# A change to a kernel

A Trainium2 kernel in Tile for eight cores. Each change is traced through the code before it is run; then its result is given, and at the end why.

## The inputs

From the reference program:

~~~python
kernel_name = 'mk_metaformer_d1_conv_nchw256_007682'
~~~

The reference program's inputs, by name, type and shape, before any split over the cores:

~~~text
x: bfloat16 [4, 256, 64, 64]
L0_conv_weight: bfloat16 [256, 256, 3, 3]
L0_conv_bias: bfloat16 [256]
L0_conv_offset_w: bfloat16 [18, 256, 3, 3]
L0_conv_offset_b: bfloat16 [18]
L0_ffn_router_w: bfloat16 [8, 256]
L0_ffn_w1: bfloat16 [8, 256, 256]
L0_ffn_b1: bfloat16 [8, 256]
L0_ffn_w2: bfloat16 [8, 256, 256]
L0_ffn_b2: bfloat16 [8, 256]
~~~

## The kernel

This version passes the check below.

~~~python
import numpy as np
import ml_dtypes
import concourse.bass as bass
import concourse.tile as tile
from concourse import mybir
from contextlib import ExitStack
F32 = mybir.dt.float32
F16 = mybir.dt.float16
BF16 = mybir.dt.bfloat16
U16 = mybir.dt.uint16
U32 = mybir.dt.uint32
I32 = mybir.dt.int32
ALU = mybir.AluOpType
ACTF = mybir.ActivationFunctionType
NT = 4
R = 8
WP = 72
E = 8
REACH = 3.0
SP = ()
C = 192
PAD = 512
M = 18 * 576
def input_shard_spec():
    return {"x": (("core_a", "core_b"), None, None, None)}
def V(ap, dims, off=0):
    return bass.AP(ap.tensor, ap.offset + off, [list(ap.ap[0])] + [list(d) for d in dims])
class K:
    def __init__(self, tc, ins, outs, es):
        self.tc, self.nc, self.ins, self.out, self.es = tc, tc.nc, ins, outs[0], es
    def constants(self):
        nc = self.nc
        tab = np.zeros((4, 32, 16, 2, 8), np.float32)
        m, r2, p8 = np.arange(16)[:, None, None], np.arange(2)[None, :, None], np.arange(8)[None, None, :]
        for g in range(4):
            for k in range(9):
                tab[g, k] = (2 * g + r2) + k // 3 - 1 - (m - 4) + 0 * p8
                tab[g, 9 + k] = p8 + 8 * (m % 2) - 4 - m // 2 + k % 3 - 1 + 0 * r2
        cen = (np.eye(256, dtype=np.float32) - 1.0 / 256).reshape(2, 128, 256).transpose(1, 0, 2)
        mk = np.zeros((128, 3), np.float32)
        mk[:, 1] = 1.0
        self.tab_d = nc.inline_tensor(tab.reshape(128, 256).astype(np.float16), "tab")
        self.cen_d = nc.inline_tensor(np.ascontiguousarray(cen).reshape(128, 512).astype(ml_dtypes.bfloat16), "cen")
        self.id16_d = nc.inline_tensor(np.eye(128, dtype=np.float16), "id16")
        self.idb_d = nc.inline_tensor(np.eye(128).astype(ml_dtypes.bfloat16), "idb")
        self.iota_d = nc.inline_tensor(np.tile(np.arange(8, dtype=np.float32), (128, 1)), "iota8")
        p, q = np.arange(128)[:, None], np.arange(128)[None, :]
        g16 = np.concatenate([p < q, np.ones((128, 128)), p % 16 == q % 16, np.tile(q % 16, (128, 1)),
                              np.tile(np.arange(96), (128, 1)), 2 * (p // 16 == np.arange(8))], 1)
        self.g16_d = nc.inline_tensor(g16.astype(np.float16), "g16")
        g32 = np.concatenate([2 * (p + 128 * np.arange(4)), np.tile(C * np.arange(8), (128, 1))], 1)
        self.g32_d = nc.inline_tensor(g32.astype(np.float32), "g32")
        i = np.arange(36)
        base = np.stack([8 * (i // 9) + (i % 9) // 3 - 1, i % 3 - 1], 1).reshape(72)
        tok = np.arange(512)
        rc = np.concatenate([tok // 64, tok % 64])
        p = np.arange(128)[:, None]
        src = np.concatenate([2 * np.arange(32)[None, :] + p // 64, p % 64], 1)
        far = np.concatenate([np.tile(base, (128, 1)), np.tile(rc, (128, 1)), src], 1)
        self.far_d = nc.inline_tensor(far.astype(np.float32), "far")
        self.top_d = nc.inline_tensor(np.tile(np.array([[0, 32]], np.float32), (128, 1)), "top")
        self.mask_d = nc.inline_tensor(mk, "hmask")
    def pools(self):
        tc, es = self.tc, self.es
        self.cst = es.enter_context(tc.sbuf_pool(name="cst", bufs=1))
        self.wk = es.enter_context(tc.sbuf_pool(name="wk", bufs=2))
        self.sp = es.enter_context(tc.sbuf_pool(name="sp", bufs=4))
        self.ps = es.enter_context(tc.psum_pool(name="ps", bufs=1))
        self.pacc = es.enter_context(tc.psum_pool(name="pacc", bufs=1))
        self.dr = es.enter_context(tc.tile_pool(name="dr", bufs=1, space=bass.MemoryType.DRAM))
    def loads(self, early):
        nc, ins, cst = self.nc, self.ins, self.cst
        pid = nc.sync.partition_id()
        half = nc.sync.snap(pid % 2)
        x = ins["x"]
        self.xr = xr = cst.tile([128, 2, 40, 64], BF16, name="xr")
        xv = x.rearrange("b (a p) h w -> p (b a) h w", p=128)
        for lo, n in ((0, 12), (12, 20)):
            nc.sync.dma_start(out=V(xr[:], [[2560, 2], [1, n * 64]], (4 + lo) * 64),
                              in_=xv[:, :, bass.ds(half * 32 + lo, n), :].rearrange("p a r w -> p a (r w)"))
        self.hm = cst.tile([128, 2], F32, name="hm")
        nc.sync.dma_start(out=self.hm[:], in_=self.mask_d[:, bass.ds(half, 2)])
        self.top = early.tile([128, 1], F32, name="top")
        nc.sync.dma_start(out=self.top[:], in_=self.top_d[:, bass.ds(half, 1)])
        self.o32 = early.tile([128, NT, 128], F32, name="o32")
        def halo(lo, at, q=nc.scalar):
            q.dma_start(out=V(xr[:], [[2560, 2], [1, 256]], at * 64),
                                in_=xv[:, :, lo:lo + 4, :].rearrange("p a r w -> p a (r w)"))
        halo(28, 0)
        self.cen = early.tile([128, 2, 256], BF16, name="cen")
        nc.scalar.dma_start(out=self.cen[:], in_=self.cen_d[:, :])
        self.idb = cst.tile([128, 128], BF16, name="idb")
        nc.scalar.dma_start(out=self.idb[:], in_=self.idb_d[:, :])
        self.own = early.tile([18, 256, 9], BF16, name="own")
        nc.scalar.dma_start(out=self.own[:], in_=ins["L0_conv_offset_w"].rearrange("o c a b -> o c (a b)"))
        halo(32, 36, nc.gpsimd)
        self.tab = early.tile([128, 16, 2, 8], F16, name="tab")
        nc.gpsimd.dma_start(out=self.tab[:], in_=self.tab_d[:, :])
        self.id16 = cst.tile([128, 128], F16, name="id16")
        nc.gpsimd.dma_start(out=self.id16[:], in_=self.id16_d[:, :])
        self.obn = cst.tile([1, 2, 9], BF16, name="obn")
        nc.gpsimd.dma_start(out=self.obn[:], in_=ins["L0_conv_offset_b"].rearrange("(u k s) -> u s k", s=2, u=1))
        self.wn = early.tile([128, 2, 256, 9], BF16, name="wn")
        wv = ins["L0_conv_weight"].rearrange("(h o) c a b -> o h c (a b)", o=128)
        for a in range(2):
            nc.gpsimd.dma_start(out=self.wn[:, a], in_=wv[:, a])
        self.onw = cst.tile([128, 128], BF16, name="onw")
        nc.vector.memset(self.onw[:], 1.0 / 256)
        self.one = cst.tile([1, 128], BF16, name="one")
        nc.vector.memset(self.one[:], 1.0)
        self.of = early.tile([128, NT, 2, WP], F16, name="of")
        nc.gpsimd.memset(self.of[:], 0.0)
        self.cT = early.tile([128, 16, 2, WP], F16, name="cT")
        for r2 in range(2):
            nc.gpsimd.tensor_copy(V(self.cT[:], [[144, 16], [8, 9], [1, 8]], r2 * WP), V(self.tab[:], [[16, 16], [0, 9], [1, 8]], r2 * 8))
    def late_loads(self):
        nc, ins, cst = self.nc, self.ins, self.cst
        self.rwn = cst.tile([8, 256], BF16, name="rwn")
        nc.gpsimd.dma_start(out=self.rwn[:], in_=ins["L0_ffn_router_w"][:, :])
        self.b1n = cst.tile([8, 256], BF16, name="b1n")
        nc.gpsimd.dma_start(out=self.b1n[:], in_=ins["L0_ffn_b1"][:, :])
        self.b2n = cst.tile([8, 256], BF16, name="b2n")
        nc.gpsimd.dma_start(out=self.b2n[:], in_=ins["L0_ffn_b2"][:, :])
        self.cbn = cst.tile([2, 128], BF16, name="cbn")
        nc.gpsimd.dma_start(out=self.cbn[:], in_=ins["L0_conv_bias"].rearrange("(a p) -> a p", p=128))
        self.g16 = cst.tile([128, 616], F16, name="g16")
        nc.gpsimd.dma_start(out=self.g16[:], in_=self.g16_d[:, :])
        self.g32 = cst.tile([128, 12], F32, name="g32")
        nc.gpsimd.dma_start(out=self.g32[:], in_=self.g32_d[:, :])
        self.iot = cst.tile([128, 8], F32, name="iot")
        nc.gpsimd.dma_start(out=self.iot[:], in_=self.iota_d[:, :])
        self.w1 = cst.tile([128, E, 2, 256], BF16, name="w1")
        nc.gpsimd.dma_start(out=self.w1[:], in_=ins["L0_ffn_w1"].rearrange("e (a p) f -> p e a f", p=128))
        self.w2 = cst.tile([128, E, 2, 256], BF16, name="w2")
        nc.gpsimd.dma_start(out=self.w2[:], in_=ins["L0_ffn_w2"].rearrange("e (a p) f -> p e a f", p=128))
    def small_weights(self):
        nc, cst, ps, idb = self.nc, self.cst, self.ps, self.idb
        self.owT = owT = cst.tile([128, 9, 2, 32], BF16, name="owT")
        nc.vector.memset(owT[:], 0.0)
        self.obT = cst.tile([1, 32], BF16, name="obT")
        nc.vector.memset(self.obT[:], 0.0)
        nc.vector.tensor_copy(self.obT[:, 0:18], self.obn[:].rearrange("u s k -> u (s k)"))
        pm = ps.tile([128, 18, 18], BF16, name="pm", tag="mi")
        for k in range(9):
            for a in range(2):
                nc.tensor.transpose(pm[:, k * 2 + a, :], V(self.own[:], [[9, 128]], (a * 128) * 9 + k), idb[0:18, 0:18])
        for a in range(2):
            nc.vector.tensor_copy(
                V(owT[:], [[64, 9], [9, 2], [1, 9]], a * 32),
                V(pm[:], [[36, 9], [1, 2], [2, 9]], a * 18))
    def other_weights(self):
        nc, cst, ps, idb = self.nc, self.cst, self.ps, self.idb
        self.rwT = cst.tile([128, 2, 8], BF16, name="rwT")
        self.b1T = cst.tile([128, 2, 8], F32, name="b1T")
        self.b2T = cst.tile([128, 2, 8], F32, name="b2T")
        self.cbT = cst.tile([128, 2], F32, name="cbT")
        pm2 = ps.tile([128, 64], BF16, name="pm2", tag="mi")
        for a in range(2):
            nc.tensor.transpose(pm2[:, a * 8:a * 8 + 8], self.rwn[:, a * 128:(a + 1) * 128], idb[0:8, 0:8])
            nc.tensor.transpose(pm2[:, 16 + a * 8:24 + a * 8], self.b1n[:, a * 128:(a + 1) * 128], idb[0:8, 0:8])
        for a in range(2):
            nc.tensor.transpose(pm2[:, 40 + a * 8:48 + a * 8], self.b2n[:, a * 128:(a + 1) * 128], idb[0:8, 0:8])
        nc.vector.tensor_copy(self.b2T[:], V(pm2[:], [[8, 2], [1, 8]], 40))
        nc.tensor.transpose(pm2[:, 32:34], self.cbn[:], idb[0:2, 0:2])
        nc.vector.tensor_copy(self.rwT[:], V(pm2[:], [[8, 2], [1, 8]]))
        nc.vector.tensor_copy(self.b1T[:], V(pm2[:], [[8, 2], [1, 8]], 16))
        nc.vector.tensor_copy(self.cbT[:], pm2[:, 32:34])
    def conv_weight(self, k):
        nc = self.nc
        if k == 0:
            self.wT = self.cst.tile([128, 9, 2, 256], BF16, name="wT")
        pw = self.ps.tile([128, 2, 256], BF16, name="pw", tag="ph")
        for a in range(2):
            for oh in range(2):
                nc.tensor.transpose(pw[:, a, oh * 128:(oh + 1) * 128],
                                    V(self.wn[:], [[9, 128]], oh * 2304 + a * 128 * 9 + k), self.idb[:])
        nc.scalar.copy(self.wT[:, k], pw[:])
    def rstd(self, pool, pvar, n, eps, masks=()):
        nc = self.nc
        v = pool.tile([128, n], F32, name="v")
        nc.vector.tensor_scalar(v[:], pvar[:], eps, None, op0=ALU.add)
        y = pool.tile([128, n], F32, name="y")
        yi = y[:].bitcast(I32)
        nc.vector.tensor_scalar(yi, v[:].bitcast(I32), 1, None, op0=ALU.logical_shift_right)
        nc.vector.tensor_scalar(yi, yi, -1.0, float(0x5F3759DF), op0=ALU.mult, op1=ALU.add)
        q = pool.tile([128, n], F32, name="q")
        for _ in range(2):
            nc.vector.tensor_tensor(q[:], y[:], y[:], op=ALU.mult)
            nc.vector.scalar_tensor_tensor(q[:], q[:], -0.5, v[:], op0=ALU.mult, op1=ALU.mult)
            nc.vector.scalar_tensor_tensor(y[:], q[:], 1.5, y[:], op0=ALU.add, op1=ALU.mult)
        for lo, msk in masks:
            nc.vector.tensor_scalar(y[:, lo:lo + 2], y[:, lo:lo + 2], msk, None, op0=ALU.mult)
        hl = pool.tile([128, 2, n], BF16, name="hl")
        nc.vector.tensor_copy(hl[:, 0], y[:])
        nc.vector.tensor_tensor(hl[:, 1], y[:], hl[:, 0], op=ALU.subtract)
        return hl
    def spread(self, hl, n, g0, tag):
        nc = self.nc
        prs = self.ps.tile([128, 512], F32, name="prs", tag=tag, bufs=2 if tag == "pp" else 1)
        for g in range(4):
            for p in range(2):
                nc.tensor.matmul(prs[:, g * 128:(g + 1) * 128], V(hl[:], [[0, 128]], p * n + g0 + g), self.idb[:],
                                 start=p == 0, stop=p == 1)
        return prs
    def variance(self, pvar, sq, g0):
        for g in range(4):
            for a in range(2):
                self.nc.tensor.matmul(pvar[:, g0 + g:g0 + g + 1], sq[:, a, g * 128:(g + 1) * 128], self.onw[:, 0:1],
                                      start=a == 0, stop=a == 1)
    def norm_begin(self, ms, early):
        nc, xr, n = self.nc, self.xr, 4 * len(ms)
        if ms[0] == 0:
            self.xn = early.tile([128, 2, 40, 64], F16, name="xn")
            self.xb = early.tile([128, 2, 8, 320], F16, name="xb")
            self.xc = {}
        pvar = None
        for i, m in enumerate(ms):
            sq = self.wk.tile([128, 2, 512], BF16, name="sq")
            if m < 2:
                pxc = self.pacc.tile([128, 2, 512], F32, name="pxc", tag="acc" if m == 0 else "py")
                half = lambda oh: pxc[:, oh]
            else:
                xc = early.tile([128, 2, 512], F16, name="xcs", bufs=3)
            for oh in range(2):
                if m >= 2:
                    ph = self.ps.tile([128, 512], F32, name="pxh", tag="pp", bufs=2)
                    half = lambda oh: ph[:]
                for a in range(2):
                    nc.tensor.matmul(half(oh), self.cen[:, a, oh * 128:(oh + 1) * 128],
                                     V(xr[:], [[1, 512]], a * 2560 + m * 512), start=a == 0, stop=a == 1)
                if m >= 2:
                    nc.scalar.copy(xc[:, oh], ph[:])
            self.xc[m] = pxc if m < 2 else xc
            nc.scalar.activation(sq[:], self.xc[m][:], ACTF.Square)
            if pvar is None:
                pvar = self.ps.tile([128, n], F32, name="pvar", tag="mi")
            self.variance(pvar, sq, 4 * i)
        return pvar
    def norm_rstd(self, ms, pvar, early):
        masks = [(0, self.hm[:, 0:1])] if 0 in ms else [(4 * ms.index(4) + 2, self.hm[:, 1:2])] if 4 in ms else []
        return self.rstd(early, pvar, 4 * len(ms), 1e-6, masks)
    def norm_end(self, ms, hl, early):
        nc, xn, xb, n = self.nc, self.xn, self.xb, 4 * len(ms)
        for i, m in enumerate(ms):
            prs = self.spread(hl, n, 4 * i, "mi" if m % 2 == 0 else "ph")
            if m < 2:
                prc = early.tile([128, 512], F32, name="prc", bufs=2)
                nc.scalar.copy(prc[:], prs[:])
                prs = prc
            nc.vector.tensor_tensor(V(xn[:], [[2560, 2], [1, 512]], m * 512), self.xc[m][:], V(prs[:], [[0, 2], [1, 512]]), op=ALU.mult)
        for m in ms:
            for a in range(2):
                nc.gpsimd.tensor_copy(V(xb[:], [[8, 8], [320, 8], [1, 8]], a * 2560 + m * 64),
                                      V(xn[:], [[64, 8], [8, 8], [1, 8]], a * 2560 + m * 512))
    def offsets(self, t):
        nc, xn = self.nc, self.xn
        po = self.ps.tile([128, 2, 64], F32, name="po", tag="mi")
        terms = [(k, a) for k in (4, 1, 7, 0, 2, 3, 5, 6, 8) for a in range(2)]
        for n, (k, a) in enumerate(terms):
            dy, dx = k // 3 - 1, k % 3 - 1
            c0, c1 = max(0, -dx), 64 - max(0, dx)
            for g in range(4):
                r0 = 4 + 8 * t + 2 * g + dy
                nc.tensor.matmul(V(po[32 * g:32 * g + 32], [[64, 2], [1, c1 - c0]], c0), self.owT[:, k, a, :],
                                 xn[:, a, r0:r0 + 2, c0 + dx:c1 + dx], start=n == 0, stop=False, skip_group_check=True)
        for g in range(4):
            nc.tensor.matmul(V(po[32 * g:32 * g + 32], [[1, 128]]), self.obT[:], self.one[:], start=False, stop=True, skip_group_check=True)
        nc.scalar.copy(V(self.of[:], [[WP, 2], [1, 64]], t * 2 * WP + 4), po[:])
        nc.scalar.copy(self.o32[:, t], V(po[:], [[1, 128]]))
    def hats(self, t, early):
        nc = self.nc
        if t == 0:
            self.hd = self.dr.tile([NT, 16, M], F16, name="hd")
        h = early.tile([128, 16, 2 * WP], F16, name="h", bufs=2)
        nc.vector.tensor_tensor(h[:], V(self.of[:], [[0, 16], [1, 2 * WP]], t * 2 * WP), V(self.cT[:], [[2 * WP, 16], [1, 2 * WP]]), op=ALU.add)
        hi = h[:].bitcast(U16)
        nc.vector.tensor_scalar(hi, hi, 0x7FFF, None, op0=ALU.bitwise_and)
        nc.vector.tensor_scalar(h[:], h[:], 1.0, 1.0, op0=ALU.min, op1=ALU.subtract)
        d = self.hd[t]
        for g in range(4):
            q = (nc.sync, nc.scalar)[g % 2] if t == 0 else nc.gpsimd
            q.dma_start(out=bass.AP(d.tensor, d.offset + 2 * g * WP, [[576, 18], [M, 16], [1, 2 * WP]]), in_=h[32 * g:32 * g + 18])
    def reach_flag(self, early):
        nc = self.nc
        ab = early.tile([128, NT * 128], F32, name="ab")
        nc.vector.tensor_scalar(ab[:].bitcast(I32), self.o32[:].rearrange("p t f -> p (t f)").bitcast(I32), 0x7FFFFFFF, None, op0=ALU.bitwise_and)
        mx = early.tile([128, 1], F32, name="mx1")
        nc.vector.reduce_max(mx[:], ab[:], axis=mybir.AxisListType.X)
        gt = early.tile([128, 1], BF16, name="gt")
        nc.vector.tensor_scalar(gt[:], mx[:], REACH, 256.0, op0=ALU.is_gt, op1=ALU.mult)
        pf = self.ps.tile([1, 1], F32, name="pf", tag="mi")
        nc.tensor.matmul(pf[:], gt[:], self.onw[:, 0:1], start=True, stop=True)
        fi = early.tile([1, 1], I32, name="fi")
        nc.vector.scalar_tensor_tensor(fi[:], V(self.S[0:1], [[1, 1]], 4), 0.0, pf[:], op0=ALU.min, op1=ALU.add)
        return fi
    def far_conv(self, flag):
        nc, tc, ps = self.nc, self.tc, self.ps
        xv = self.ins["x"].rearrange("b (a p) h w -> p (b a) (h w)", p=128)
        flag = nc.values_load(flag[0:1, 0:1], min_val=0, max_val=128)
        od = self.dr.tile([NT * 18, 512], F32, name="od")
        with tc.If(flag > 0), tc.sbuf_pool(name="far", bufs=1) as fp:
            far = fp.tile([128, 1129], F32, name="far")
            nc.gpsimd.dma_start(out=far[:], in_=self.far_d[:, :])
            do = od[:]
            for g in range(4):
                for s in range(2):
                    nc.gpsimd.dma_start(out=bass.AP(do.tensor, do.offset + s * 512 + g * 128, [[1024, 9], [18 * 512, NT], [1, 128]]),
                                        in_=self.o32[32 * g + 9 * s:32 * g + 9 * s + 9])
            xT = fp.tile([128, 32, 256], F16, name="fxT")
            vr = fp.tile([128, 32], F32, name="fvr")
            xf = fp.tile([128, 2, 128], BF16, name="xf")
            sq = fp.tile([128, 256], F32, name="fsq")
            with tc.For_i(0, 32, 1) as b:
                nc.gpsimd.dma_start(out=xf[:], in_=xv[:, :, bass.ds(b * 128, 128)])
                px = ps.tile([128, 256], F32, name="px", tag="ph")
                for a in range(2):
                    nc.tensor.matmul(px[:], xf[:, a, :], self.cen[:, a, :], start=a == 0, stop=a == 1)
                nc.scalar.activation(sq[:], px[:], ACTF.Square)
                nc.vector.reduce_sum(vr[:, bass.ds(b, 1)], sq[:], axis=mybir.AxisListType.X)
                nc.vector.tensor_copy(xT[:, bass.ds(b, 1), :].rearrange("p u c -> p (u c)"), px[:])
            nc.vector.tensor_scalar(vr[:], vr[:], 1.0 / 256, None, op0=ALU.mult)
            hl = self.rstd(fp, vr, 32, 1e-6)
            rs = fp.tile([128, 32], F32, name="frs")
            nc.vector.tensor_tensor(rs[:], hl[:, 0], hl[:, 1], op=ALU.add)
            nc.vector.tensor_tensor(xT[:], xT[:], V(rs[:], [[1, 32], [0, 256]]), op=ALU.mult)
            nc.vector.tensor_scalar(far[:, 72:584], far[:, 72:584], self.top[:], None, op0=ALU.add)
            p = fp.tile([128, 2, 512], F32, name="fp")
            h = [fp.tile([128, 512], F32, name=f"fh{i}") for i in range(2)]
            hx = fp.tile([128, 512], F16, name="fhx")
            S = fp.tile([128, 512], F16, name="fS")
            blk = fp.tile([128, 256], F16, name="blk")
            wk = fp.tile([128, 2, 256], BF16, name="fwk")
            smp = fp.tile([128, 2, 512], F16, name="fsmp")
            pa = self.acc
            pw = self.pacc.tile([128, 2, 512], F32, name="pw2", tag="py")
            def hat(dst, pos, src):
                nc.vector.tensor_scalar(h[0][:], pos, src, None, op0=ALU.subtract)
                nc.vector.tensor_scalar(h[1][:].bitcast(I32), h[0][:].bitcast(I32), 0x7FFFFFFF, None, op0=ALU.bitwise_and)
                nc.vector.tensor_scalar(dst, h[1][:], 1.0, 1.0, op0=ALU.min, op1=ALU.subtract)
            def zero(t):
                for a in range(2):
                    nc.vector.memset(t[:, a], 0.0)
            def add(dst, src):
                nc.vector.tensor_copy(h[0][:], src)
                nc.vector.tensor_tensor(dst, dst, h[0][:], op=ALU.add)
            with tc.For_i(0, NT, 1) as t:
                zero(pw)
                with tc.For_i(0, 9, 1) as k:
                    i = t * 9 + k
                    nc.gpsimd.dma_start(out=p[:], in_=od[bass.ds(i * 2, 2), :].rearrange("s f -> (s f)").partition_broadcast(128))
                    for s in range(2):
                        nc.vector.tensor_tensor(p[:, s], p[:, s], far[:, 72 + 512 * s:584 + 512 * s], op=ALU.add)
                        nc.vector.tensor_scalar(p[:, s], p[:, s], far[:, bass.ds(i * 2 + s, 1)], None, op0=ALU.add)
                    hat(hx[:], p[:, 1], far[:, 1128:1129])
                    nc.vector.tensor_copy(wk[:], self.wT[:, bass.ds(k, 1)].rearrange("p u a o -> p (u a) o"))
                    zero(pa)
                    with tc.For_i(0, 32, 1) as b:
                        hat(S[:], p[:, 0], far[:, bass.ds(b + 1096, 1)])
                        nc.vector.tensor_tensor(S[:], S[:], hx[:], op=ALU.mult)
                        nc.vector.tensor_copy(blk[:], xT[:, bass.ds(b, 1), :].rearrange("p u c -> p (u c)"))
                        for a in range(2):
                            pb = ps.tile([128, 512], F32, name="pb", tag="ph")
                            nc.tensor.matmul(pb[:], blk[:, a * 128:(a + 1) * 128], S[:], start=True, stop=True)
                            add(pa[:, a], pb[:])
                    nc.vector.tensor_copy(smp[:], pa[:])
                    for oh in range(2):
                        pb = ps.tile([128, 512], F32, name="pb", tag="ph")
                        for a in range(2):
                            nc.tensor.matmul(pb[:], wk[:, a, oh * 128:(oh + 1) * 128], smp[:, a, :], start=a == 0, stop=a == 1)
                        add(pw[:, oh], pb[:])
                xt = self.xr[:, :, bass.ds(t * 8 + 4, 8), :].rearrange("p a r w -> p a (r w)")
                nc.vector.tensor_tensor(xt, xt, pw[:], op=ALU.add)
            nc.vector.memset(self.wT[:].rearrange("p k a o -> p (k a o)"), 0.0)
            zero(self.acc)
    def blocks(self, t):
        nc = self.nc
        if t == 0:
            self.xT = self.cst.tile([128, NT, 8, 256], F16, name="xT")
        for jj in range(2):
            pt = self.ps.tile([128, 4, 256], F16, name="pt", tag="ph")
            for j4 in range(4):
                for a in range(2):
                    nc.tensor.transpose(pt[:, j4, a * 128:(a + 1) * 128],
                                        self.xb[:, a, jj * 4 + j4, 64 * t:64 * t + 128], self.id16[:])
            nc.any.tensor_copy(self.xT[:, t, jj * 4:jj * 4 + 4, :], pt[:])
    def sample(self, t, k):
        nc, sp = self.nc, self.sp
        groups = (0, 1, 3, 6) if t == 0 else (0, 3, 6)
        if k in groups:
            self.k0 = k
            n = 576 * (([*groups, 9])[groups.index(k) + 1] - k)
            self.xh = self.wk.tile([128, 2, 1728], F16, name="xh")
            self.yh = self.wk.tile([128, 1728], F16, name="yh")
            d = self.hd[t]
            for s in range(2):
                nc.sync.dma_start(out=self.xh[:, s, 0:n], in_=bass.AP(d.tensor, d.offset + s * M + (9 + k) * 576, [[0, 16], [2 * M, 8], [1, n]]))
            nc.sync.dma_start(out=self.yh[:, 0:n], in_=bass.AP(d.tensor, d.offset + k * 576, [[M, 16], [0, 8], [1, n]]))
        o = (k - self.k0) * 576
        S = sp.tile([128, 8, 9, 16], F16, name="S")
        nc.vector.tensor_tensor(V(S[:], [[16, 71], [8, 2], [1, 8]]), V(self.xh[:], [[8, 71], [1736, 2], [1, 8]], o),
                                V(self.yh[:], [[8, 71], [8, 2], [1, 8]], o), op=ALU.mult)
        self.S = S
        smp = sp.tile([128, 2, 512], F16, name="smp")
        for a in range(2):
            pp = self.ps.tile([128, 512], F32, name="pp", tag="pp", bufs=2)
            for n, j in enumerate((0, 2, 4, 6, 1, 3, 5, 7)):
                c0, c1 = max(0, 8 * j - 4), min(64, 8 * j + 12)
                nc.tensor.matmul(V(pp[:], [[64, 8], [1, c1 - c0]], c0), self.xT[:, t, j, a * 128:(a + 1) * 128],
                                 V(S[:], [[144, 8], [1, c1 - c0]], j * 16 + c0 - (8 * j - 4)),
                                 start=n == 0, stop=n == 7, skip_group_check=True)
            nc.scalar.copy(smp[:, a, :], pp[:])
        return smp
    def weigh(self, t, k, smp):
        nc = self.nc
        if k == 0:
            self.acc = self.pacc.tile([128, 2, 512], F32, name="acc", tag="acc")
        for oh in range(2):
            for a in range(2):
                nc.tensor.matmul(self.acc[:, oh, :], self.wT[:, k, a, oh * 128:(oh + 1) * 128], smp[:, a, :],
                                 start=k == 0 and a == 0, stop=k == 8 and a == 1)
    def post(self, t):
        nc, wk, ps, lt = self.nc, self.wk, self.ps, self.late
        acc = self.acc
        tt = lt.tile([128, 2, 512], F32, name="tt", bufs=3)
        tb = lt.tile([128, 2, 512], F16, name="tb")
        for a in range(2):
            nc.vector.scalar_tensor_tensor(tt[:, a, :], acc[:, a, :], self.cbT[:, a:a + 1],
                                           V(self.xr[:], [[1, 512]], a * 2560 + (4 + 8 * t) * 64),
                                           op0=ALU.add, op1=ALU.add)
        nc.vector.tensor_copy(tb[:], tt[:])
        sparse = t in SP
        if sparse:
            xin = lt.tile([128, PAD + 1024, 2], F16, name="xin", bufs=2)
            nc.vector.memset(xin[:, 0:PAD], 0.0)
            nc.vector.memset(xin[:, PAD + 512:], 0.0)
            lnw = V(xin[:], [[1, 2], [2, 512]], PAD * 2)
            lnc = lambda a, lo, n: V(xin[:], [[2, n]], (PAD + lo) * 2 + a)
        else:
            ln = lt.tile([128, 2, 512], F16, name="ln", bufs=2)
            lnw = ln[:]
            lnc = lambda a, lo, n: ln[:, a, lo:lo + n]
        pmean = ps.tile([128, 512], F32, name="pmean", tag="mi")
        for a in range(2):
            nc.tensor.matmul(pmean[:], self.onw[:], tb[:, a, :], start=a == 0, stop=a == 1)
        xc = lt.tile([128, 2, 512], F16, name="xc")
        nc.vector.tensor_tensor(xc[:], tt[:], V(pmean[:], [[0, 2], [1, 512]]), op=ALU.subtract)
        sq = wk.tile([128, 2, 512], BF16, name="sq")
        nc.scalar.activation(sq[:], xc[:], ACTF.Square)
        pvar = ps.tile([128, 4], F32, name="pvar", tag="mi")
        self.variance(pvar, sq, 0)
        hl = self.rstd(lt, pvar, 4, 1e-5)
        prs = self.spread(hl, 4, 0, "mi")
        nc.vector.tensor_tensor(lnw, xc[:], V(prs[:], [[0, 2], [1, 512]]), op=ALU.mult)
        (nc.vector if sparse else nc.gpsimd).tensor_tensor(tt[:], tt[:], lnw, op=ALU.add)
        pl = ps.tile([128, 4, 8], F32, name="pl", tag="mi")
        for g in range(4):
            for a in range(2):
                nc.tensor.matmul(pl[:, g, :], lnc(a, g * 128, 128), self.rwT[:, a, :], start=a == 0, stop=a == 1)
        lg = lt.tile([128, 4, 8], F32, name="lg")
        nc.vector.tensor_copy(lg[:], pl[:])
        mx = lt.tile([128, 4, 8], F32, name="mx")
        mi = lt.tile([128, 4, 8], U32, name="mi")
        for g in range(4):
            nc.vector.max(mx[:, g, :], lg[:, g, :])
            nc.vector.max_index(mi[:, g, :], mx[:, g, :], lg[:, g, :])
        mif = lt.tile([128, 4, 2], F32, name="mif")
        nc.vector.tensor_copy(mif[:], mi[:, :, 0:2])
        dd = lt.tile([128, 4, 2], F32, name="dd")
        nc.vector.tensor_tensor(dd[:, :, 0], mx[:, :, 0], mx[:, :, 1], op=ALU.subtract)
        nc.vector.tensor_tensor(dd[:, :, 1], mx[:, :, 1], mx[:, :, 0], op=ALU.subtract)
        nc.scalar.activation(dd[:], dd[:], ACTF.Tanh, scale=0.5)
        nc.vector.tensor_scalar(dd[:], dd[:], 1.0, 0.5, op0=ALU.add, op1=ALU.mult)
        ws = lt.tile([128, 4], F32, name="ws")
        nc.vector.tensor_tensor(ws[:], dd[:, :, 0], dd[:, :, 1], op=ALU.add)
        nc.vector.tensor_scalar(ws[:], ws[:], 1e-12, None, op0=ALU.max)
        nc.vector.reciprocal(ws[:], ws[:])
        nc.vector.tensor_tensor(dd[:], dd[:], V(ws[:], [[1, 4], [0, 2]]), op=ALU.mult)
        cm = lt.tile([128, 4, 8], BF16, name="cm", bufs=4)
        oh = lt.tile([128, 2, 4, 8], F32, name="oh")
        e0 = lt.tile([128, 2, 4, 8], F32, name="e0")
        for s in range(2):
            nc.vector.tensor_tensor(oh[:, s], V(self.iot[:], [[0, 4], [1, 8]]), V(mif[:], [[2, 4], [0, 8]], s), op=ALU.is_equal)
            nc.vector.tensor_tensor(e0[:, s], oh[:, s], V(dd[:], [[2, 4], [0, 8]], s), op=ALU.mult)
        nc.vector.tensor_tensor(cm[:], e0[:, 0], e0[:, 1], op=ALU.add)
        st = dict(t=t, tt=tt, lnc=lnc, cm=cm)
        if sparse:
            self.route(st, xin, oh, mif, dd)
        else:
            self.spread_weights(st)
        return st
    def spread_weights(self, st):
        nc, ps, lt, t, cm = self.nc, self.ps, self.late, st["t"], st["cm"]
        pc = ps.tile([8, 512], BF16, name="pc", tag="mi")
        for g in range(4):
            nc.tensor.transpose(pc[:, g * 128:(g + 1) * 128], cm[:, g, :], self.idb[:])
        cmT = lt.tile([8, 512], BF16, name="cmT", bufs=3)
        nc.vector.tensor_copy(cmT[:], pc[:])
        if not hasattr(self, "cb_d"):
            self.cb_d = self.dr.tile([NT, 8, 512], BF16, name="cb_d")
        dq = nc.sync if t == NT - 1 else nc.gpsimd
        dq.dma_start(out=self.cb_d[t], in_=cmT[:])
        cb = lt.tile([128, 8, 512], BF16, name="cb", bufs=2)
        sc = self.cb_d[t]
        dq.dma_start(out=cb[:], in_=bass.AP(sc.tensor, sc.offset, [[0, 128], [1, 4096]]))
        st["cmT"], st["cb"] = cmT, cb
    def route(self, st, xin, oh, mif, dd):
        nc, ps, lt, g16 = self.nc, self.ps, self.late, self.g16
        tri, one, e16 = g16[:, 0:128], g16[:, 128:256], g16[:, 256:384]
        m = lt.tile([128, 4, 8], F16, name="m")
        nc.vector.tensor_tensor(m[:], oh[:, 0], oh[:, 1], op=ALU.add)
        pk = ps.tile([128, 4, 8], F32, name="pk", tag="mi")
        nc.tensor.matmul(pk[:], tri, m[:], start=True, stop=False, skip_group_check=True)
        for d in range(1, 4):
            nc.tensor.matmul(pk[:, d:4], one, m[:, 0:4 - d], start=False, stop=d == 3, skip_group_check=True)
        pa = lt.tile([128, 4, 8], F32, name="pa2")
        nc.vector.tensor_tensor(pa[:], pk[:], V(self.g32[:], [[0, 4], [1, 8]], 4), op=ALU.add)
        sel = lt.tile([128, 2, 4, 8], F32, name="sel")
        nc.vector.tensor_tensor(sel[:], oh[:], V(pa[:], [[0, 2], [1, 32]]), op=ALU.mult)
        pos = lt.tile([128, 8], F32, name="pos")
        nc.vector.reduce_sum(pos[:], sel[:].rearrange("p s g e -> p (s g) e"), axis=mybir.AxisListType.X)
        rk = lt.tile([128, 2, 4], F32, name="rk")
        for s in range(2):
            nc.vector.scalar_tensor_tensor(rk[:, s], mif[:, :, s], -float(C), pos[:, s * 4:s * 4 + 4], op0=ALU.mult, op1=ALU.add)
        rm = lt.tile([128, 1], F32, name="rm")
        nc.vector.reduce_max(rm[:], rk[:].rearrange("p s g -> p (s g)"), axis=mybir.AxisListType.X)
        ov = lt.tile([128, 1], BF16, name="ov")
        nc.vector.tensor_scalar(ov[:], rm[:], float(C) - 0.5, 256.0, op0=ALU.is_gt, op1=ALU.mult)
        po = ps.tile([1, 1], F32, name="pov", tag="mi")
        nc.tensor.matmul(po[:], ov[:], self.onw[:, 0:1], start=True, stop=True)
        st["over"] = lt.tile([1, 1], I32, name="over", bufs=2)
        nc.vector.tensor_copy(st["over"][:], po[:])
        nc.vector.tensor_scalar(pos[:], pos[:], float(8 * C - 1), None, op0=ALU.min)
        pi = lt.tile([128, 3, 8], I32, name="pi")
        nc.vector.tensor_copy(pi[:, 0], pos[:])
        nc.vector.tensor_scalar(pi[:, 1], pi[:, 0], 15, None, op0=ALU.bitwise_and)
        nc.vector.tensor_scalar(pi[:, 2], pi[:, 0], 4, None, op0=ALU.logical_shift_right)
        lh = lt.tile([128, 2, 8], F32, name="lh")
        nc.vector.tensor_copy(lh[:], pi[:, 1:3])
        pix = ps.tile([128, 96], F32, name="pix", tag="mi")
        for n in range(8):
            A = lt.tile([128, 128], F16, name="A", bufs=2)
            B = lt.tile([128, 96], F16, name="B", bufs=2)
            nc.vector.tensor_scalar(A[:], g16[:, 384:512], lh[:, 0, n:n + 1], self.g32[:, n % 4:n % 4 + 1], op0=ALU.is_equal, op1=ALU.mult)
            nc.vector.tensor_scalar(B[:], g16[:, 512:608], lh[:, 1, n:n + 1], None, op0=ALU.is_equal)
            nc.tensor.matmul(pix[:], A[:], B[:], start=n == 0, stop=n == 7)
        idx = lt.tile([128, 96], U16, name="idx")
        nc.vector.tensor_scalar(idx[:], pix[:], 2.0 * PAD, 2.0 * (PAD + 511), op0=ALU.add, op1=ALU.min)
        xs = lt.tile([128, 8 * C, 2], F16, name="xs", bufs=1)
        for c in range(3):
            nc.gpsimd.indirect_copy(xs[:, c * 512:(c + 1) * 512], xin[:], idx[:, c * 32:(c + 1) * 32], i_know_this_is_slow=True)
        F = lt.tile([128, 8, 8], F16, name="F")
        nc.vector.tensor_tensor(F[:], V(pos[:], [[1, 8], [0, 8]]), V(g16[:], [[0, 8], [1, 8]], 608), op=ALU.mult)
        pf = ps.tile([128, 64], F32, name="pf2", tag="mi")
        nc.tensor.matmul(pf[:], e16, F[:], start=True, stop=True)
        idx2 = lt.tile([128, 64], U16, name="idx2", bufs=2)
        nc.vector.tensor_copy(idx2[:], pf[:])
        d16 = lt.tile([128, 4, 2], F16, name="d16")
        nc.vector.tensor_copy(d16[:], dd[:])
        wb = lt.tile([128, 2, 512], F16, name="wb", bufs=2)
        for s in range(2):
            pb = ps.tile([128, 512], F32, name="pwb", tag="mi")
            for g in range(4):
                nc.tensor.matmul(pb[:, g * 128:(g + 1) * 128], V(d16[:], [[0, 128]], g * 2 + s), self.id16[:], start=True, stop=True)
            nc.scalar.copy(wb[:, s], pb[:])
        st.update(xs=xs, idx2=idx2, wb=wb)
    def few_in(self, st, e):
        nc = self.nc
        if e == 0:
            st["ys"] = self.late.tile([128, 8 * C, 2], F16, name="ys", bufs=1)
        ph = self.ps.tile([128, 2, C], F32, name="ph", tag="ph")
        hs = self.sp.tile([128, 2, C], BF16, name="hs")
        for f in range(2):
            for a in range(2):
                nc.tensor.matmul(ph[:, f], self.w1[:, e, a, f * 128:(f + 1) * 128], V(st["xs"][:], [[2, C]], e * C * 2 + a),
                                 start=a == 0, stop=a == 1)
            nc.scalar.activation(hs[:, f], ph[:, f], ACTF.Gelu, bias=self.b1T[:, f, e:e + 1])
        st[e] = hs
    def few_out(self, st, e):
        nc = self.nc
        if e % 2 == 0:
            st["py"] = self.pacc.tile([128, 2, 512], F32, name="py", tag="py")
        for oh in range(2):
            o = st["py"][:, e % 2, oh * C:(oh + 1) * C]
            for f in range(2):
                nc.tensor.matmul(o, self.w2[:, e, f, oh * 128:(oh + 1) * 128], st[e][:, f], start=f == 0, stop=f == 1)
            nc.vector.tensor_scalar(V(st["ys"][:], [[2, C]], e * C * 2 + oh), o, self.b2T[:, oh, e:e + 1], None, op0=ALU.add)
    def combine(self, st):
        nc, lt = self.nc, self.late
        ga = lt.tile([128, 2, 512, 2], F16, name="ga")
        for s in range(2):
            nc.gpsimd.indirect_copy(ga[:, s], st["ys"][:], st["idx2"][:, s * 32:(s + 1) * 32], i_know_this_is_slow=True)
        for s in range(2):
            nc.vector.tensor_tensor(ga[:, s], ga[:, s], V(st["wb"][:], [[1, 512], [0, 2]], s * 512), op=ALU.mult)
        nc.vector.tensor_tensor(ga[:, 0], ga[:, 0], ga[:, 1], op=ALU.add)
        rs = lt.tile([128, 2, 512], BF16, name="rs", bufs=2)
        nc.vector.tensor_tensor(rs[:], st["tt"][:], V(ga[:], [[1, 2], [2, 512]]), op=ALU.add)
        st["rs"] = rs
    def crowded(self, st):
        nc, tc = self.nc, self.tc
        flag = nc.values_load(st["over"][0:1, 0:1], min_val=0, max_val=128)
        with tc.If(flag > 0):
            d = dict(st)
            self.spread_weights(d)
            for e in range(E):
                self.expert_in(d, e, "ph")
                self.expert_out(d, e)
            nc.vector.tensor_tensor(st["rs"][:], st["tt"][:], d["py"][:], op=ALU.add)
    def expert_in(self, st, e, tag, lo=0, n=512):
        nc = self.nc
        hs = V(self.sp.tile([128, 2, 512], BF16, name="hs")[:], [[512, 2], [1, n]])
        for f in range(2):
            ph = self.ps.tile([128, n], F32, name="ph", tag=tag, bufs=2 if tag == "pp" else 1)
            for a in range(2):
                nc.tensor.matmul(ph[:], self.w1[:, e, a, f * 128:(f + 1) * 128], st["lnc"](a, lo, n), start=a == 0, stop=a == 1)
            nc.scalar.activation(hs[:, f, :], ph[:], ACTF.Gelu, bias=self.b1T[:, f, e:e + 1])
        nc.vector.tensor_tensor(hs, hs, V(st["cb"][:], [[0, 2], [1, n]], e * 512 + lo), op=ALU.mult)
        st[e] = hs
    def expert_out(self, st, e, lo=0, n=512):
        nc = self.nc
        if e == 0:
            if lo == 0:
                st["py"] = self.pacc.tile([128, 2, 512], F32, name="py", tag="py")
            for oh in range(2):
                nc.tensor.matmul(st["py"][:, oh, lo:lo + n], self.b2n[:, oh * 128:(oh + 1) * 128], st["cmT"][:, lo:lo + n],
                                 start=True, stop=False, skip_group_check=True)
        for oh in range(2):
            for f in range(2):
                nc.tensor.matmul(st["py"][:, oh, lo:lo + n], self.w2[:, e, f, oh * 128:(oh + 1) * 128], st[e][:, f, :],
                                 start=False, stop=e == E - 1 and f == 1, skip_group_check=True)
    def finish(self, t, st, lo=0, n=512):
        nc, tc = self.nc, self.tc
        if t in SP:
            rs = st["rs"]
        else:
            rs = self.late.tile([128, 2, n], BF16, name=f"rs{n}", bufs=2)
            nc.vector.tensor_tensor(rs[:], st["tt"][:, :, lo:lo + n], st["py"][:, :, lo:lo + n], op=ALU.add)
        recv = self.late.tile([128, 8, 2, n], BF16, name=f"recv{n}", bufs=512 // n)
        with tc.collective(replica_groups=[list(range(8))], shared_outs=[recv[:]], sems=1) as cc:
            (sem,) = cc.sems
            inc = cc.remote_dma_broadcast_einops(recv[:].rearrange("p r a f -> p r (a f)"), rs[:].rearrange("p a f -> p (a f)"),
                                                 remote_sem=sem, repeat="R p f -> S p R f")
            cc.wait_inc(sem, inc, acquire=[recv[:]])
        ov = self.out.rearrange("b (a p) (h t r) w -> t b h a p (r w)", p=128, h=2, t=NT)
        for b in range(4):
            for h in range(2):
                (nc.gpsimd if t == 0 else nc.sync).dma_start(out=ov[t, b, h].rearrange("a p f -> p a f")[:, :, lo:lo + n], in_=recv[:, 2 * b + h])
    def run(self):
        tc = self.tc
        self.constants()
        self.pools()
        st, moe = {}, []
        def steps(t):
            if t not in SP:
                runs = [(0, 512)] if t < NT - 1 else [(0, 256), (256, 256)]
                work = [(e, *r) for r in runs for e in range(E)]
                def out(i):
                    e, lo, n = work[i]
                    self.expert_out(st[t], e, lo, n)
                    if e == E - 1:
                        self.finish(t, st[t], lo, n)
                for i, (e, lo, n) in enumerate(work):
                    def f(tag, i=i, e=e, lo=lo, n=n):
                        self.expert_in(st[t], e, tag, lo, n)
                        if i:
                            out(i - 1)
                    yield f
                yield lambda tag: out(len(work) - 1)
                return
            for e in range(E):
                def f(tag, e=e):
                    self.few_in(st[t], e)
                    if e:
                        self.few_out(st[t], e - 1)
                yield f
            def g(tag):
                self.few_out(st[t], E - 1)
                self.combine(st[t])
            yield g
            if t in SP:
                def h(tag):
                    self.crowded(st[t])
                    self.finish(t, st[t])
                yield h
        def slot(t, k, smp):
            i = t * 9 + k + 1
            nxt = self.sample(i // 9, i % 9) if i < 9 * NT else None
            self.weigh(t, k, smp)
            return nxt
        with tc.sbuf_pool(name="early", bufs=1) as early:
            self.loads(early)
            self.small_weights()
            near, rest = [0, 1], [2, 3, 4]
            hl = self.norm_rstd(near, self.norm_begin(near, early), early)
            self.norm_end(near, hl, early)
            self.offsets(0)
            self.hats(0, early)
            pv = self.norm_begin(rest, early)
            self.blocks(0)
            for k in range(2):
                self.conv_weight(k)
            hl = self.norm_rstd(rest, pv, early)
            smp = self.sample(0, 0)
            self.norm_end(rest, hl, early)
            self.late_loads()
            self.offsets(1)
            self.hats(1, early)
            for k in range(2, 9):
                self.conv_weight(k)
            self.blocks(1)
            for k in range(9):
                smp = slot(0, k, smp)
                if k == 0:
                    self.offsets(2)
                    self.hats(2, early)
                    self.blocks(2)
                if k == 2:
                    self.offsets(3)
                    self.hats(3, early)
                    self.blocks(3)
                if k == 7:
                    flag = self.reach_flag(early)
                    self.other_weights()
            self.far_conv(flag)
        self.late = self.es.enter_context(tc.sbuf_pool(name="late", bufs=1, reuse_waits="tile"))
        st[0] = self.post(0)
        todo = {t: list(steps(t)) for t in range(NT)}
        def do(t, n=1, tag="ph"):
            for _ in range(min(n, len(todo[t]))):
                todo[t].pop(0)(tag)
        for t in range(1, NT):
            for k in range(9):
                smp = slot(t, k, smp)
                if t == 1 and k >= 6:
                    do(0)
                if t == 2:
                    do(0 if todo[0] else 1)
                if t == 3 and k < 6:
                    do(1)
            st[t] = self.post(t)
        do(2, 9, "pp")
        do(3, 99, "pp")
def kernel(tc, ins, outs):
    with ExitStack() as es:
        K(tc, ins, outs, es).run()
~~~

## The check

Each version is built for the chip and then run in the instruction-level simulator with its race detector on. The run must end, and the outputs must be finite and agree with the reference within bounds. A version can fail by a data race, a semaphore race, a deadlock, NaN or inf, wrong values, a read of memory that it has not written, or a refusal by the build. The simulator fills memory that was never written with NaN and refuses most reads of bytes that still belong to an earlier tile. Tile gives a tile its slot at its first write; tiles of one tag take their slots in the order in which the code first writes them, while other ready work may be reordered; a deadlock over slots is found when the kernel is built.

## Change 1, to the kernel above

~~~diff
--- before.py
+++ after.py
@@ -17,7 +17,7 @@
 WP = 72
 E = 8
 REACH = 3.0
-SP = ()
+SP = (0, 1)
 C = 192
 PAD = 512
 M = 18 * 576
@@ -578,7 +578,7 @@
     def few_out(self, st, e):
         nc = self.nc
         if e % 2 == 0:
-            st["py"] = self.pacc.tile([128, 2, 512], F32, name="py", tag="py")
+            st["py"] = self.pacc.tile([128, 2, 512], F32, name="py", tag="py" if st["t"] < SP[-1] else "acc")
         for oh in range(2):
             o = st["py"][:, e % 2, oh * C:(oh + 1) * C]
             for f in range(2):
@@ -594,17 +594,47 @@
         nc.vector.tensor_tensor(ga[:, 0], ga[:, 0], ga[:, 1], op=ALU.add)
         rs = lt.tile([128, 2, 512], BF16, name="rs", bufs=2)
         nc.vector.tensor_tensor(rs[:], st["tt"][:], V(ga[:], [[1, 2], [2, 512]]), op=ALU.add)
-        st["rs"] = rs
-    def crowded(self, st):
-        nc, tc = self.nc, self.tc
-        flag = nc.values_load(st["over"][0:1, 0:1], min_val=0, max_val=128)
+        st["rs"], st["ga"] = rs, ga
+    def crowded(self, sts):
+        nc, tc, ps, lt = self.nc, self.tc, self.ps, self.late
+        fl = lt.tile([1, 2], I32, name="fl")
+        nc.vector.tensor_tensor(fl[:, 0:1], sts[0]["over"][:], sts[1]["over"][:], op=ALU.add)
+        nc.vector.scalar_tensor_tensor(fl[:, 1:2], V(sts[1]["ga"][0:1], [[1, 1]]), 3.0e38, fl[:, 0:1], op0=ALU.is_gt, op1=ALU.add)
+        flag = nc.values_load(fl[0:1, 1:2], min_val=0, max_val=257)
+        cd = self.dr.tile([8, 512], BF16, name="cd")
         with tc.If(flag > 0):
-            d = dict(st)
-            self.spread_weights(d)
-            for e in range(E):
-                self.expert_in(d, e, "ph")
-                self.expert_out(d, e)
-            nc.vector.tensor_tensor(st["rs"][:], st["tt"][:], d["py"][:], op=ALU.add)
+            we = self.wk.tile([128, 2, 512], BF16, name="sq")
+            hs = self.sp.tile([128, 2, 512], BF16, name="hs")
+            be = lt.tile([128, 2], F32, name="be")
+            cbe = lt.tile([128, 2, 512], F16, name="tb")[:, 0].bitcast(BF16)
+            cmT = lt.tile([8, 512], BF16, name="cmT", bufs=3)
+            py = self.pacc.tile([128, 2, 512], F32, name="pyc", tag="acc")
+            for st in sts:
+                tt = st["tt"]
+                pc = ps.tile([8, 512], BF16, name="pc", tag="mi")
+                for g in range(4):
+                    nc.tensor.transpose(pc[:, g * 128:(g + 1) * 128], st["cm"][:, g, :], self.idb[:])
+                nc.vector.tensor_copy(cmT[:], pc[:])
+                nc.gpsimd.dma_start(out=cd[:], in_=cmT[:])
+                for oh in range(2):
+                    nc.tensor.matmul(py[:, oh, :], self.b2n[:, oh * 128:(oh + 1) * 128], cmT[:], start=True, stop=True)
+                nc.vector.tensor_tensor(tt[:], tt[:], py[:], op=ALU.add)
+                with tc.For_i(0, E, 1) as e:
+                    nc.gpsimd.dma_start(out=cbe, in_=cd[bass.ds(e, 1), :].rearrange("s f -> (s f)").partition_broadcast(128))
+                    nc.vector.tensor_copy(we[:, 0], self.w1[:, bass.ds(e, 1)].rearrange("p u a f -> p (u a f)"))
+                    nc.vector.tensor_copy(we[:, 1], self.w2[:, bass.ds(e, 1)].rearrange("p u a f -> p (u a f)"))
+                    nc.vector.tensor_copy(be[:], self.b1T[:, :, bass.ds(e, 1)].rearrange("p f u -> p (f u)"))
+                    for f in range(2):
+                        ph = ps.tile([128, 512], F32, name="ph", tag="ph")
+                        for a in range(2):
+                            nc.tensor.matmul(ph[:], we[:, 0, a * 256 + f * 128:a * 256 + (f + 1) * 128], st["lnc"](a, 0, 512), start=a == 0, stop=a == 1)
+                        nc.scalar.activation(hs[:, f, :], ph[:], ACTF.Gelu, bias=be[:, f:f + 1])
+                    nc.vector.tensor_tensor(hs[:], hs[:], V(cbe, [[0, 2], [1, 512]]), op=ALU.mult)
+                    for oh in range(2):
+                        for f in range(2):
+                            nc.tensor.matmul(py[:, oh, :], we[:, 1, f * 256 + oh * 128:f * 256 + (oh + 1) * 128], hs[:, f, :], start=f == 0, stop=f == 1)
+                    nc.vector.tensor_tensor(tt[:], tt[:], py[:], op=ALU.add)
+                nc.vector.tensor_copy(st["rs"][:], tt[:])
     def expert_in(self, st, e, tag, lo=0, n=512):
         nc = self.nc
         hs = V(self.sp.tile([128, 2, 512], BF16, name="hs")[:], [[512, 2], [1, n]])
@@ -634,12 +664,14 @@
         else:
             rs = self.late.tile([128, 2, n], BF16, name=f"rs{n}", bufs=2)
             nc.vector.tensor_tensor(rs[:], st["tt"][:, :, lo:lo + n], st["py"][:, :, lo:lo + n], op=ALU.add)
-        recv = self.late.tile([128, 8, 2, n], BF16, name=f"recv{n}", bufs=512 // n)
-        with tc.collective(replica_groups=[list(range(8))], shared_outs=[recv[:]], sems=1) as cc:
+        if lo == 0:
+            self.recv = self.late.tile([128, 8192], BF16, name="recv")
+        recv = V(self.recv[:], [[2 * n, 8], [n, 2], [1, n]], lo * 16)
+        with tc.collective(replica_groups=[list(range(8))], shared_outs=[recv], sems=1) as cc:
             (sem,) = cc.sems
-            inc = cc.remote_dma_broadcast_einops(recv[:].rearrange("p r a f -> p r (a f)"), rs[:].rearrange("p a f -> p (a f)"),
+            inc = cc.remote_dma_broadcast_einops(V(self.recv[:], [[2 * n, 8], [1, 2 * n]], lo * 16), rs[:].rearrange("p a f -> p (a f)"),
                                                  remote_sem=sem, repeat="R p f -> S p R f")
-            cc.wait_inc(sem, inc, acquire=[recv[:]])
+            cc.wait_inc(sem, inc, acquire=[recv])
         ov = self.out.rearrange("b (a p) (h t r) w -> t b h a p (r w)", p=128, h=2, t=NT)
         for b in range(4):
             for h in range(2):
@@ -676,11 +708,6 @@
                 self.few_out(st[t], E - 1)
                 self.combine(st[t])
             yield g
-            if t in SP:
-                def h(tag):
-                    self.crowded(st[t])
-                    self.finish(t, st[t])
-                yield h
         def slot(t, k, smp):
             i = t * 9 + k + 1
             nxt = self.sample(i // 9, i % 9) if i < 9 * NT else None
@@ -730,13 +757,17 @@
         for t in range(1, NT):
             for k in range(9):
                 smp = slot(t, k, smp)
-                if t == 1 and k >= 6:
-                    do(0)
-                if t == 2:
-                    do(0 if todo[0] else 1)
-                if t == 3 and k < 6:
-                    do(1)
+                if t == 3 and k < 5:
+                    do(0, 2 if k < 4 else 1)
             st[t] = self.post(t)
+        for _ in range(4):
+            do(2, 1, "pp")
+            do(1, 2)
+        do(1)
+        do(2, 4, "pp")
+        self.crowded([st[t] for t in SP])
+        for t in SP:
+            self.finish(t, st[t])
         do(2, 9, "pp")
         do(3, 99, "pp")
 def kernel(tc, ins, outs):
~~~

### Trace

1. The diff, hunk by hunk.
- `SP = (0, 1)`: tiles 0 and 1 now go through `route`, `few_in`, `few_out` and `combine`. The tags `xin`, `xs`, `ys`, `ga`, `wb`, `idx` and others of pool `late` come into use.
- `few_out`: the PSUM tag is "py" for t=0 and "acc" for t=1.
- `combine`/`crowded`: `ga` is kept. `crowded` now takes both states, adds in place to each `tt`, and uses `sq`, `hs`, `tb`, `cmT`, PSUM tags `acc`, `mi`, `ph`, DRAM `cd`, and a loop over 8 experts inside an If.
- `finish`: one `recv` of 8192 BF16 per t, viewed through `V`.
- `steps`: the step `h` is gone.
- `run`: the steps of t=0 move to t=3, k<5; those of t=1 follow `post(3)`; then `crowded`, then the finishes.

2. Do the step counts match? `steps(0)` yields 8 `f` plus `g`, which is 9. At t=3, k=0..3 takes 2 each and k=4 takes 1, so 9. For t=1: four trips of `do(1, 2)` give 8, and `do(1)` gives `g`. For t=2: four, then four, then the rest, with 9 in all. `st[1]["rs"]` and `st[1]["ga"]` exist before `crowded` reads them. The counts agree.

3. PSUM space. `mi` 1 bank, `ph` 1 (`pt` is 4*256*2 = 2048 bytes), `pp` 2, `acc` 2, `py` 2: 8 banks. `pyc` and the t=1 `py` share tag `acc` at the same shape, so nothing grows. In `few_out`, each bank holds two column ranges of 192, and each f=0/f=1 pair finishes before the next `start`, so a later `first_mm` clears only bits whose sum is complete; the Trainium skill's PSUM page says that data stays. That closes.

4. SBUF space, in bytes per partition rounded to 32.
- `cst`: 57888 (with `xT` 16384, `xr` 10240, `wT` 9216, `w1` and `w2` 16384 together).
- `wk`: 2*(2048+6912+3456) = 24832. `sp`: 4*(2304+2048+2048) = 25600.
- `late`: `tt` 12288, `tb` 2048, `ln` 4096, `xc` 2048, `xin` 12288 make 32768. `cmT` 3072 and `cb` 16384 make 52224. `xs` and `ys` 12288, `wb`, `ga`, `rs` 12288, `rs512` 4096, `rs256` 2048, `recv` 16384 make 99328. The small tiles of `rstd`, `post`, `route`, `fl`, `be` add 128+1248+2304+64 = 3744. Sum 103072.
Total 211392. The Trainium skill's SBUF page gives about 208 KiB usable. It fits with about 1,400 bytes left, so a space refusal is not seen, though the margin is thin.

5. `xs` has `bufs=1`. Its t=1 write is in `post(1)`, while `few_in(0)` comes at t=3. Is that a cycle? `xs(1)` waits for `few_in(0, 7)`. `few_in(0)` needs `xs(0)`, `ph` and `hs`; nothing in the t=2 samples, in `post(2)` or in the first t=3 trips reads `xs(1)`, since only `few_in(1)` does. Other ready work on the Pool engine may pass the waiting `indirect_copy`. No cycle here. `ys(1)` waits for `combine(0)`, which also precedes it in code.

6. Now `tt`, the tile with the longest new life. It is written as `tt = lt.tile([128, 2, 512], F32, name="tt", bufs=3)` in every `post`, and no hunk alters that line. Four tiles share three slots: tt(0), tt(1), tt(2) take the slots, and tt(3) needs the first one released. Who last touches each?
- tt(0): `combine(0)`, and then `crowded`, by `tt = st["tt"]` and `nc.vector.tensor_tensor(tt[:], tt[:], py[:], op=ALU.add)`.
- tt(1): `combine(1)` and `crowded`.
- tt(2): `finish(2)`, emitted after `crowded`.
In the old code `do(0 ...)` at t=2 ran `finish(0)` before `post(3)`, so one slot came free. Now tt(0) is held until the If of `crowded`. A release depends on all accessors, and an If is scheduled as one unit, so an untaken branch does not free it earlier.

7. Can `crowded` run before the first write of tt(3)? Take tag `acc`, one slot. Code order of first writes: acc(3) in `weigh(3, 0)`, then four `py` tiles of `few_out(1)` at e=0, 2, 4, 6, then `pyc` in `crowded`. acc(3) is released only after its readers:
`nc.vector.scalar_tensor_tensor(tt[:, a, :], acc[:, a, :], ...)` in `post(3)`.
Those very instructions make the first write of tt(3). So:
- tt(3) waits for the release of tt(0), hence for `crowded`;
- `crowded` reads `fl`, built from `sts[1]["ga"]`, hence `combine(1)`, hence `few_out(1)`, and it also writes `pyc`;
- `few_out(1)` at e=0 waits for the `acc` slot, hence for the readers of acc(3);
- those readers are the writes of tt(3).
The cycle is closed.

8. Could another `tt` slot come free instead? tt(1) is also read by `combine(1)` and `crowded`, on the same chain. tt(2) is released by `finish(2)`, reached in `do(2, 9, "pp")`. That finish writes `rs512` and `recv`; `recv` is one slot whose tiles are first written in code order t=0, 1, 2, and finish(0) reads `st["rs"]`, written by `crowded`. Moreover slots cannot be granted to tt(3) by way of tt(2) without that chain. Reordering ready work therefore breaks none of the edges.

9. The remaining places. `cm` has 4 slots, `xin` 2, `idx2` 2, `wb` 2, `over` 2 for two sparse tiles. `hs` has 4 slots and step order 1:2. In `crowded`, `cbe` is half of a `tb` tile of 1024 bytes viewed as 512 BF16, fully written by the DMA before the multiply. That DMA is on gpsimd, same dtype, and `cd` is written before it under Tile's tracking. `fl[:, 1:2]` reads one F16 element of `ga`, already written by the multiply and add. VectorE ops take only `py` from PSUM. GpSimd touches SBUF only. `recv` views cover 2*n*8 elements at offset lo*16: for n=512 it is 8192; for n=256 it is 0..4095 and 4096..8191, in bounds. The internals of the collective are not printed.

10. Forecast. One fault was found: tt(3) needs tt(0)'s slot, whose release sits behind `few_out(1)` in tag `acc`, which sits behind the reads that write tt(3). It holds on every schedule and needs no data. Slots are granted while the kernel is built, so the build should report a deadlock before any simulation. A space refusal ranks second, with about 1,400 bytes to spare by the sum above.

Verdict before the run: it deadlocks (chance of passing: 4 in 100).

### Result

The version deadlocked.

~~~text
concourse.bass_interp.DeadlockException: Deadlock detected!
Tile tt_2701 (needed by I-2703, InstTensorScalarPtr from kernel.py::427) is waiting for a slot of tag 'tt' (without tag= or offset=, a tile's tag is its name) of pool 'late' (bufs=3); all of that tag's slots are held by tt_1347, tt_1796, tt_2245.
Tile py_2827 (needed by I-2828, InstMatmult from kernel.py::585) is waiting for a slot of tag 'acc' of pool 'pacc' (bufs=1); all of that tag's slots are held by acc_2368.
Tile ph_2924 (needed by I-2925, InstMatmult from kernel.py::644) is waiting for a slot of tag 'pp' of pool 'ps' (bufs=2); all of that tag's slots are held by ph_2881, ph_2885.
Tile hs_2880 (needed by I-2884, InstActivation from kernel.py::645) is waiting for a slot of tag 'hs' (without tag= or offset=, a tile's tag is its name) of pool 'sp' (bufs=4); all of that tag's slots are held by hs_2812, hs_2820, hs_2852, hs_2866.
Tile ph_2908 (needed by I-2910, InstMatmult from kernel.py::574) is waiting for a slot of tag 'ph' (without tag= or offset=, a tile's tag is its name) of pool 'ps' (bufs=1); all of that tag's slots are held by ph_2894.
If the tiles on a line above must be live at the same time, raise bufs= for their tag or give some of them another tag.
Core 0, ins I-2704, InstTensorScalarPtr from kernel.py::427 deadlocked waiting for instruction I-2703, InstTensorScalarPtr from kernel.py::427 to start in instruction I-2704
Core 0, ins I-2705, InstTensorCopy from kernel.py::430 deadlocked waiting for instruction I-2703, InstTensorScalarPtr from kernel.py::427 to complete in instruction I-2705
Core 0, ins I-2705, InstTensorCopy from kernel.py::430 deadlocked waiting for instruction I-2704, InstTensorScalarPtr from kernel.py::427 to complete in instruction I-2705
Core 0, ins I-2708, InstMatmult from kernel.py::444 deadlocked waiting for instruction I-2705, InstTensorCopy from kernel.py::430 to complete in instruction I-2708
[cut]
~~~

## Trying a fix

Steps 6 to 8 found this: tt_2701 is tt(3), held out by tt_1347, tt_1796 and tt_2245, while py_2827 waits on acc_2368. A fourth tt slot cuts the cycle. Trimming rs512, rs256 and cmT by one slot each pays its 4096 bytes. The message is cut.

~~~diff
--- before.py
+++ after.py
@@ -422,5 +422,5 @@
         nc, wk, ps, lt = self.nc, self.wk, self.ps, self.late
         acc = self.acc
-        tt = lt.tile([128, 2, 512], F32, name="tt", bufs=3)
+        tt = lt.tile([128, 2, 512], F32, name="tt", bufs=4)
         tb = lt.tile([128, 2, 512], F16, name="tb")
         for a in range(2):
@@ -494,5 +494,5 @@
         for g in range(4):
             nc.tensor.transpose(pc[:, g * 128:(g + 1) * 128], cm[:, g, :], self.idb[:])
-        cmT = lt.tile([8, 512], BF16, name="cmT", bufs=3)
+        cmT = lt.tile([8, 512], BF16, name="cmT", bufs=2)
         nc.vector.tensor_copy(cmT[:], pc[:])
         if not hasattr(self, "cb_d"):
@@ -608,5 +608,5 @@
             be = lt.tile([128, 2], F32, name="be")
             cbe = lt.tile([128, 2, 512], F16, name="tb")[:, 0].bitcast(BF16)
-            cmT = lt.tile([8, 512], BF16, name="cmT", bufs=3)
+            cmT = lt.tile([8, 512], BF16, name="cmT", bufs=2)
             py = self.pacc.tile([128, 2, 512], F32, name="pyc", tag="acc")
             for st in sts:
@@ -663,5 +663,5 @@
             rs = st["rs"]
         else:
-            rs = self.late.tile([128, 2, n], BF16, name=f"rs{n}", bufs=2)
+            rs = self.late.tile([128, 2, n], BF16, name=f"rs{n}", bufs=1)
             nc.vector.tensor_tensor(rs[:], st["tt"][:, :, lo:lo + n], st["py"][:, :, lo:lo + n], op=ALU.add)
         if lo == 0:
~~~

tt(3) no longer waits for crowded, so acc(3) is read and few_out(1) proceeds. The total stays 211392 bytes: 4096 added, 2048, 1024 and 1024 removed. The third cmT waits only for expert_out(2, 0) and its DMA, rs512 serves t=2 alone, and the second rs256 waits for the first send. The remaining risk is a hidden fault in the loop of crowded or in the two halves of recv. Chance of passing: 66 in 100.

The patched version passed the check.

The run confirms the whole patch, not each hunk alone, and it was not run on a chip. It cures the fault: the fourth `tt` has its own slot and the change stays. It gives up slack: the `cmT` of `crowded` waits for that of t=2, and the second `rs256` for the first send. By the sum of step 4, trimming `rs512` and `cmT` already sufficed, about 4,500 bytes against 4096, so `rs256` could keep its second slot.

## Why change 1 failed

The rule is Tile's: a slot is freed only after every accessor of its tile, and a reader inside an If counts even when the arm is not taken. In the kernel before the change, `do(0 if todo[0] else 1)` at t=2 brought `finish(0)` ahead of `post(3)`, so one of the three `tt` slots came free in time.

On a chip. The build stops while the instructions are being ordered, so no program exists and nothing reaches a chip.

The trace in hindsight. Step 7 decided it, with step 6 supplying the holders. Step 8 is false in its reason: it has tt(2) held because "That finish writes `rs512` and `recv`". The last access to tt(2) is the `tensor_tensor` that writes `rs512`; `recv` comes after it. What holds tt(2) is the tag `hs`: the tiles of `few_in(1)` wait for `few_out(1)`, so later `expert_in` calls of t=2 get no slot. The sums of step 4 recount to 211392 of about 212,800 bytes, and the patched version has the same total. Step 9 is false where it says that VectorE ops take only `py` from PSUM: `nc.vector.tensor_copy(cmT[:], pc[:])` in `crowded` reads `pc`, a PSUM tile of tag `mi`. Each of those instructions still has only one PSUM input, so nothing fails by it. The patched version built and passed with `crowded` in it, but the result does not show whether its arm was taken.

To carry over. When a change defers the last reader of a rotating tile past the first write of its tag that needs its slot, count the live tiles against `bufs`, and follow what the deferred reader itself needs, tag by tag, back to that write.
